# A change to a kernel

A Trainium2 kernel in raw Bass. Each change is traced through the code before it is run; then its result is given, and at the end why.

## The inputs

From the reference program:

~~~python
kernel_name = 'mk_hybrid_d1_jaxref_r4_ed8cb4'
~~~

The reference program's inputs, by name, type and shape:

~~~text
L0_attn_a_u: float32 [2, 2048, 256]
L0_attn_a_W_in: float32 [1288, 256]
L0_attn_a_conv_w: float32 [768, 4]
L0_attn_a_conv_b: float32 [768]
L0_attn_a_dt_bias: float32 [8]
L0_attn_a_A_log: float32 [8]
L0_attn_a_D: float32 [8]
L0_attn_a_norm_w: float32 [512]
L0_attn_a_W_out: float32 [256, 512]
L0_attn_b_w_qkv: float32 [3072, 256]
L0_attn_b_w_out: float32 [256, 1024]
L0_attn_b_ln_w: float32 [256]
L0_attn_b_ln_b: float32 [256]
L0_ffn_Wr: float32 [8, 256]
L0_ffn_br: float32 [8]
L0_ffn_Wl1: float32 [8, 256, 1024]
L0_ffn_bl1: float32 [8, 1024]
L0_ffn_Wl2: float32 [8, 512, 256]
L0_ffn_bl2: float32 [8, 256]
L0_ffn_biases_N: float32 [8]
~~~

## The kernel

This version passes the check below. Parts that the changes do not touch are left out, as marked.

~~~python
import concourse.bass as bass
from concourse import mybir
from contextlib import ExitStack
B, L, D = 2, 2048, 256
P = 128
NC = L // P
NQ = B * NC
KD = D // P
H, HD = 8, 64
DI = H * HD
NS = 128
CONV = DI + 2 * NS
MC = CONV // P
TAPS = 4
E, HF = 8, 512
TOPK = 2
KF = HF // P
SLOTS_T = B * L * TOPK // P + E - 1
ST = SLOTS_T + 1
AH, AD = 16, 64
AI = AH * AD
KA = AI // P
EPS = 1e-5
NTOK = B * L
# ... lines 25 to 29 left out
C_K128 = C_TOK + NQ
C_REV = C_K128 + NQ
C_PAD = C_REV + E
C_N = C_PAD + 1
def hybrid_block(nc: bass.Bass, u, w_in, conv_w, conv_b, dt_bias, a_log, d_skip, norm_w, w_mix_out,
# ... lines 35 to 39 left out
    ds = bass.ds
    ctx = ExitStack()
    with ctx:
        def sb(name, cols, dt=f32):
            return ctx.enter_context(nc.sbuf_tensor(name, [P, cols], dt))
        def sem(name):
            return ctx.enter_context(nc.semaphore(name))
        X = sb("X", NQ * D)
        KEEP = sb("KEEP", NQ * D)
        W1 = sb("W1", E * KD * 2 * HF)
        W1v = W1[:, :].rearrange("p (e k n) -> p e k n", e=E, k=KD)
        CST = sb("CST", C_N)
        WR = sb("WR", KD * E)
        STATS = sb("STATS", NQ * 6)
        MEAN, RSTD, VARE, RST2 = (sb(n, NQ) for n in ("MEAN", "RSTD", "VARE", "RST2"))
        TMP = [sb(f"TMP{i}", NQ) for i in range(3)]
# ... lines 56 to 60 left out
        PHASE = sb("PHASE", 18848)
        Xv = X[:, :].rearrange("p (q d) -> p q d", d=D)
        KEEPv = KEEP[:, :].rearrange("p (q d) -> p q d", d=D)
        STv = STATS[:, :].rearrange("p (q s) -> p q s", s=6)
        ident = CST[:, C_ID:C_ID + P]
        def carve(base):
            at = [0]
            def take(cols):
                at[0] += cols
                assert at[0] <= base.shape[1], at[0]
                return base[:, at[0] - cols:at[0]]
            return take
        BK = [ctx.enter_context(nc.psum_tensor(f"BK{i}", [P, 512], f32)) for i in range(8)]
# ... lines 74 to 77 left out
        def need(eng, s, value):
            if not isinstance(value, int) or value > 0:
                eng.wait_ge(s, value)
        class Steps:
            def __init__(self, eng, s):
                self.eng, self.s, self.n = eng, s, 0
            def __call__(self, instruction):
                instruction.then_inc(self.s, 1)
                self.n += 1
                return self.n
            def after(self, n=None):
                self.eng.wait_ge(self.s, self.n if n is None else n)
            def clear(self):
                if self.n:
                    self.after()
                    self.eng.sem_clear(self.s)
                    self.n = 0
        bar = sem("phase_done")
        bars = {}
        def barrier(eng, gp=False):
            n = bars[id(eng)] = bars.get(id(eng), 0) + 1
            eng.drain().then_inc(bar, 1)
            eng.wait_ge(bar, 5 * n)
        dve_step, act_step, pool_step, pe_step = sem("dve_step"), sem("act_step"), sem("pool_step"), sem("pe_step")
        loaded_x, loaded_small, loaded_w1, loaded_w2 = sem("loaded_x"), sem("loaded_small"), sem("loaded_w1"), sem("loaded_w2")
        stored_x, zeroed = sem("stored_x"), sem("zeroed")
        xn_dram = nc.dram_tensor("xn_dram", [NTOK + P, D], f32, kind="Internal").ap()
        acc_dram = nc.dram_tensor("acc_dram", [NTOK + P, D], f32, kind="Internal").ap()
        take = carve(PHASE)
        WIN = take(KD * 1288).rearrange("p (k n) -> p k n", k=KD)
        WOUT = take(4 * D).rearrange("p (k n) -> p k n", k=4)
        CW = take(MC * TAPS).rearrange("p (m s) -> p m s", m=MC)
        CB = take(MC)
        DTB, ALG, DSK = take(H), take(H), take(H)
        NW = take(4)
        PA, PNC, PEC, PDT, PWD, PET = (take(NQ * H) for _ in range(6))
        XB = take(MC * 2 * 131).rearrange("p (m b t) -> p m b t", m=MC, b=2)
        ACC = take(MC * 2 * P).rearrange("p (m b t) -> p m b t", m=MC, b=2)
        XC = take(MC * 2 * P).rearrange("p (m b t) -> p m b t", m=MC, b=2)
        XTS = take(2 * D).rearrange("p (k b t) -> p k b t", k=KD, b=2)
        XS, XDT, XDEC, DX, ZS, SST = (take(2 * DI).rearrange("p (b n) -> p b n", b=2) for _ in range(6))
        BT = take(2 * NS).rearrange("p (b n) -> p b n", b=2)
        Y = take(2 * DI).rearrange("p (b n) -> p b n", b=2)
        YT = take(2 * 4 * P).rearrange("p (b k t) -> p b k t", b=2, k=4)
        LM = W1[:, (E - 1) * KD * 2 * HF:].rearrange("p (b h i) -> p b h i", b=2, h=H)
        SS = take(NQ)
        ANOW = take(2 * H).rearrange("p (b h) -> p b h", b=2)
# ... lines 125 to 127 left out
        XNB0 = W1[:, (E - 1) * KD * 2 * HF:].rearrange("p (s n) -> p s n", s=4)
        XT0 = XDT
        take = carve(PHASE)
        W2 = take(E * KF * D).rearrange("p (e k n) -> p e k n", e=E, k=KF)
        B1 = take(E * 2 * HF).rearrange("p (e n) -> p e n", e=E)
        B2 = take(E * D).rearrange("p (e n) -> p e n", e=E)
        ftake = carve(KEEP)
        XG, YO = (ftake(2 * D).rearrange("p (b n) -> p b n", b=2) for _ in range(2))
        XTF = ftake(2 * D).rearrange("p (b k t) -> p b k t", b=2, k=KD)
        HA, HB, HT = (ftake(2 * HF).rearrange("p (b n) -> p b n", b=2) for _ in range(3))
        HTv = HT.rearrange("p b (k t) -> p b k t", t=P)
        def rstd_steps(dve, st, act_sq, act_done, n_call, mean, rstd, vare, extra=None):
            me, m2e, mo, m2o = STv[:, :, 1], STv[:, :, 2], STv[:, :, 4], STv[:, :, 5]
            t0, t1, t2 = (t[:, :] for t in TMP)
            a = st(dve.tensor_tensor(t0, me, mo, ALU.add))
            b = st(dve.tensor_tensor(t1, me, mo, ALU.subtract))
            c = st(dve.tensor_tensor(t2, m2e, m2o, ALU.add))
            st.after(a)
            st(dve.tensor_scalar(mean[:, :], t0, 0.5, None, ALU.mult))
            st.after()
            d = st(dve.tensor_tensor(t0, t1, t1, ALU.mult))
            st(dve.tensor_scalar(t2, t2, 1.0 / D, EPS, ALU.mult, ALU.add))
            st.after()
            st(dve.scalar_tensor_tensor(vare[:, :], t0, 0.25, t2, ALU.mult, ALU.add))
            st.after()
            root(dve, st, act_sq, act_done, n_call, vare[:, :], rstd[:, :])
        def root(dve, st, ready, done, n, v, r):
            dve.tensor_copy(TMP[0][:, :], v).then_inc(ready, 1)
            dve.wait_ge(done, n)
            st(dve.reciprocal(r, TMP[1][:, :]))
            st.after()
            st(dve.tensor_tensor(TMP[2][:, :], r, r, ALU.mult))
            st.after()
            st(dve.tensor_tensor(TMP[2][:, :], TMP[2][:, :], v, ALU.mult))
            st.after()
            st(dve.tensor_scalar(TMP[2][:, :], TMP[2][:, :], -0.5, 1.5, ALU.mult, ALU.add))
            st.after()
# ... lines 165 to 170 stand in the diff
        class Norm:
            def __init__(self, tag, xnb, xt, w8, mean, rstd, keep, store):
                self.xn, self.tr, self.xt, self.pj, self.kept = (
                    sem(f"{n}_{tag}") for n in ("normed", "transposed", "xt_ready", "projected", "kept"))
                self.st = [sem(f"normed_stored{s}_{tag}") for s in range(4 if store else 0)]
                self.xnb, self.xT, self.w8, self.mean, self.rstd = xnb, xt, w8, mean, rstd
                self.keep, self.store = keep, store
        def chunks(eng, body):
            for s in range(4):
                body(0, s)
            with eng.Fori(1, NC // 4) as i:
                for s in range(4):
                    body(i, s)
        def norm_dve(dve, N):
            def body(i, s):
                c = 4 * i + s
                need(dve, N.tr, c - 3)
                if N.store:
                    need(dve, N.st[s], 16 * i)
                for b in range(2):
                    q = 2 * c + b
                    ins = dve.tensor_scalar(N.xnb[:, s, b * D:(b + 1) * D], Xv[:, ds(q, 1), :], N.mean[:, ds(q, 1)],
                                            N.rstd[:, ds(q, 1)], ALU.subtract, ALU.mult)
                ins.then_inc(N.xn, 1)
            chunks(dve, body)
        def norm_act(act, N):
            def body(i, s):
# ... lines 198 to 201 left out
                act.wait_ge(N.tr, c + 1)
                act.activation(N.xT[:, s % 2], BK[s % 2][:, :], ACT.Copy).then_inc(N.xt, 1)
            chunks(act, body)
        def norm_pe(pe, N, dest):
            def transpose(i, s):
                c = 4 * i + s
                need(pe, N.xt, c - 1)
                pe.wait_ge(N.xn, c + 1)
                for j in range(2 * KD):
                    t = pe.transpose(BK[s % 2][:, j * P:(j + 1) * P], N.xnb[:, s, j * P:(j + 1) * P], ident)
                t.then_inc(N.tr, 1)
            def project(i, s):
                c = 4 * i + s
                pe.wait_ge(N.xt, c + 1)
                for b in range(2):
                    for k in range(KD):
                        j = b * KD + k
                        m = pe.matmul(dest[:, ds(c * 16 + b * 8, 8)], N.xT[:, s % 2, j * P:(j + 1) * P],
                                      N.w8[:, k, :], start=k == 0, stop=k == KD - 1)
                m.then_inc(N.pj, 1)
            def body(i, s):
                transpose(i, s)
                if s:
                    project(i, s - 1)
                elif not isinstance(i, int):
                    project(i - 1, 3)
            chunks(pe, body)
            project(NC // 4 - 1, 3)
        def norm_sp(sp, N):
            rows = xn_dram[0:NTOK].rearrange("(b l) d -> b l d", b=2)
            def body(i, s):
                c = 4 * i + s
                sp.wait_ge(N.xn, c + 1)
                sp.dma_start(rows[:, ds(c * P, P), :].rearrange("b p d -> p b d"),
                             N.xnb[:, s].rearrange("p (b d) -> p b d", b=2)).then_inc(N.st[s], 16)
            chunks(sp, body)
            for s in range(4):
                sp.wait_ge(N.st[s], 16 * (NC // 4))
        wdt = WIN[:, :, DI + CONV:DI + CONV + H]
        norm_a = Norm("a", XNB0, XT0, wdt, MEAN, RSTD, True, False)
        wr8 = WR[:, :].rearrange("p (k n) -> p k n", k=KD)
        M = {n: sem("mix_" + n) for n in (
# ... lines 244 to 246 left out
        R = [{n: sem(f"{n}_{f}") for n in (
            "exp_in", "exp_out", "masks", "counts", "onehot_dve", "onehot_pool", "listed", "lists", "idx",
            "gath0", "gath1", "tr", "xt", "up0", "up1", "ha", "silu", "hb", "gated", "htr", "ht", "y", "yo",
            "scat0", "scat1", "e_ready")} for f in range(2)]
        def router_scratch(base):
            t = carve(base)
            r = {}
            for n in ("SC", "W", "SBI", "EQ", "OH1", "OH2", "M12", "INC", "RK"):
                r[n] = t(NQ * E)
            for n in ("MX", "Z", "R1", "V1", "P1", "G1", "T1", "TI"):
                r[n] = t(NQ)
            r["TWO"] = t(NQ * 4)
# ... lines 259 to 262 left out
            r["CMP"] = t(E * NQ)
# ... lines 264 to 266 left out
            r["XNB"] = t(4 * 2 * D).rearrange("p (s n) -> p s n", s=4)
            r["XT"] = t(2 * 2 * D).rearrange("p (s n) -> p s n", s=2)
# ... lines 269 to 272 left out
        def route_dve(dve, st, f):
# ... lines 274 to 276 left out
            rev = repeat(CST[:, C_REV:C_REV + E], NQ)
            st(dve.tensor_tensor(v3(sc), v3(BK[2][:, 0:NQ * E]), repeat(ROUTE_B[:, 0:E], NQ), ALU.add))
            st.after()
            st(dve.tensor_reduce(g["MX"], v3(sc), AX.X, ALU.max))
            st(dve.tensor_tensor(v3(sbi), v3(sc), repeat(ROUTE_B[:, E:2 * E], NQ), ALU.add))
            st.after()
            dve.tensor_tensor(v3(w), v3(sc), spread(g["MX"], E), ALU.subtract).then_inc(r["exp_in"], 1)
# ... lines 284 to 326 left out
            last = v3(g["INC"])[:, NQ - 1, :]
            cmp3 = g["CMP"].rearrange("p (e k) -> p e k", e=E)
            st(dve.tensor_tensor(cmp3, spread(last, NQ), repeat(CST[:, C_K128:C_K128 + NQ], E), ALU.is_gt))
# ... lines 330 to 334 left out
            st(dve.tensor_tensor(g["CNT"], g["END"], g["CNT"], ALU.subtract))
            st.after()
            st(dve.tensor_scalar(g["CNT"], g["CNT"], float(P), None, ALU.mult))
            st(dve.tensor_tensor(g["INC"], g["INC"], g["RK"], ALU.subtract))
# ... lines 339 to 341 left out
            st(dve.tensor_tensor(v3(g["INC"]), v3(g["INC"]), repeat(g["CNT"], NQ), ALU.add))
            st.after()
            ti = g["TI"].bitcast(i32)
            for k in range(TOPK):
# ... lines 346 to 358 left out
                st(dve.tensor_tensor(g[f"V{k + 1}"], CST[:, C_TOK:C_TOK + NQ], row, ALU.subtract))
# ... lines 360 to 377 left out
        def onehots(eng, st, f, pool):
            g, r = G, R[f]
            def body(i):
                for at in (x for x in range(8) if (x in POOLS) == pool):
# ... lines 382 to 384 left out
                    if pool:
                        now = g["NOW"][:, 4 * s:4 * s + 4]
                        row, tile, token, gate = (now[:, j:j + 1] for j in range(4))
                        st(eng.tensor_copy(now, g["TWO"][:, ds(16 * i + 4 * s, 4)]))
                        st.after()
                    else:
                        row, tile, token, gate = (g[f"{n}{k + 1}"][:, ds(4 * i + s, 1)] for n in ("R", "P", "V", "G"))
# ... lines 392 to 399 left out
            with eng.Fori(1, NQ // 4) as i:
# ... lines 401 to 407 left out
        def route_pe(pe, f):
# ... lines 409 to 415 left out
            with pe.Fori(0, NQ // 4) as i:
                done = {True: 0, False: 0}
                for at in range(8):
                    pool = at in POOLS
                    done[pool] += 1
                    each = len(POOLS) if pool else 8 - len(POOLS)
                    pe.wait_ge(r["onehot_pool" if pool else "onehot_dve"], each * i + done[pool])
# ... lines 423 to 425 left out
        def experts(eng_name, eng, st, f, acc):
# ... lines 427 to 431 left out
            def fetch_expert(t):
                eng.load(coming, EXPERT[0:1, ds(t, 1)])
# ... lines 434 to 437 left out
            def gather(t, p):
                need(eng, r["tr"], t - 1)
                eng.wait_ge(r["idx"], 1)
                st(eng.tensor_copy(IDC[:, p:p + 1], IDX[:, ds(t, 1)]))
# ... lines 442 to 445 left out
            def scatter(t, h, p):
# ... lines 447 to 449 left out
                st(eng.tensor_copy(IDC[:, 2 + p:3 + p], IDX[:, ds(t, 1)]))
# ... lines 451 to 454 left out
            def pe_transpose(t, h, p):
                need(eng, r["xt"], t)
                eng.wait_ge(gath[p], 16 * (h + 1))
                for k in range(KD):
                    i = eng.transpose(BK[4][:, k * P:(k + 1) * P], XG[:, p, k * P:(k + 1) * P], ident)
                i.then_inc(r["tr"], 1)
            def pe_up(t, p, n):
# ... lines 462 to 464 left out
                if n == 0:
                    eng.wait_ge(r["xt"], t + 1)
                need(eng, r["hb" if n else "ha"], t - 1)
                for k in range(KD):
                    i = eng.matmul(BK[2 * p + n][:, :], XTF[:, p, k, :],
                                   W1v[:, ds(e, 1), k, n * HF:(n + 1) * HF], start=k == 0, stop=k == KD - 1)
# ... lines 471 to 479 left out
            def pe_down(t, p):
# ... lines 481 to 483 left out
                for k in range(KF):
                    i = eng.matmul(BK[6][:, 0:D], HTv[:, p, k, :], W2[:, ds(e, 1), k, :],
                                   start=k == 0, stop=k == KF - 1)
                i.then_inc(r["y"], 1)
            def act_xt(t, p):
                need(eng, r["up1"], t - 1)
                eng.wait_ge(r["tr"], t + 1)
                eng.activation(XTF[:, p], BK[4][:, 0:D], ACT.Copy).then_inc(r["xt"], 1)
# ... lines 492 to 498 left out
            def dve_hidden(t, p):
# ... lines 500 to 503 left out
                eng.tensor_tensor(HA[:, p], BK[2 * p][:, :], B1[:, ds(e, 1), 0:HF], ALU.add).then_inc(r["ha"], 1)
                eng.wait_ge(r["up1"], t + 1)
                need(eng, r["htr"], t - 1)
                eng.tensor_tensor(HB[:, p], BK[2 * p + 1][:, :], B1[:, ds(e, 1), HF:2 * HF], ALU.add
# ... lines 508 to 512 left out
            def dve_out(t, h, p):
# ... lines 514 to 516 left out
                st(eng.tensor_tensor(YO[:, p], BK[6][:, 0:D], B2[:, ds(e, 1), :], ALU.add))
                st.after()
                eng.tensor_scalar(YO[:, p], YO[:, p], GATE[:, ds(t, 1)], None, ALU.mult).then_inc(r["yo"], 1)
            def body(h, parts=(0, 1)):
                for p in parts:
# ... lines 522 to 559 left out
                    gather(t, t % 2)
                st.clear()
            if eng_name == "act":
                act_xt(0, 0)
                act_silu(0, 0)
                act_xt(1, 1)
            if eng_name == "dve":
                fetch_expert(0)
                dve_hidden(0, 0)
            body(0)
            with eng.Fori(1, SLOTS_T // 2 - 1) as h:
                body(h)
            body(SLOTS_T // 2 - 1)
            body(SLOTS_T // 2, (0,))
            if eng_name == "pool":
                eng.wait_ge(scat[0], 16 * (SLOTS_T // 2 + 1))
                eng.wait_ge(scat[1], 16 * (SLOTS_T // 2))
        take = carve(PHASE)
        WQKV = take(3 * KD * AI).rearrange("p (s k n) -> p s k n", s=3, k=KD)
# ... lines 579 to 585 stand in the diff
        SMX = take(2 * 8)
        SEX = take(2 * 2 * 8).rearrange("p (j n) -> p j n", j=2)
        SPR = take(2 * 8)
        OA = take(2 * HF).rearrange("p (b n) -> p b n", b=2)
        OT = take(2 * AI).rearrange("p (b k t) -> p b k t", b=2, k=KA)
        XR = take(2 * D).rearrange("p (b n) -> p b n", b=2)
        A = {n: sem("att_" + n) for n in (
            "w", "x", "xh", "tr", "xt", "xd", "kd", "vd", "v1", "q0", "q1", "kds", "vds", "v1s", "prod", "sin", "sexp",
            "out", "otr", "ot", "po", "x3", "mix", "x3b")}
# ... lines 595 to 604 stand in the diff
            sp.dma_start(CB, conv_b.rearrange("(m p) -> p m", p=P), allow_slow_non_contiguous=True).then_inc(loaded_small, 16)
            sp.dma_start(NW, norm_w.rearrange("(m p) -> p m", p=P), allow_slow_non_contiguous=True).then_inc(loaded_small, 16)
            for dst, src in ((DTB, dt_bias), (ALG, a_log), (DSK, d_skip), (ROUTE_B[:, 0:E], b_route),
                             (ROUTE_B[:, E:2 * E], bias_n)):
                sp.dma_start(dst, src.unsqueeze(0).broadcast_to([P, 8])).then_inc(loaded_small, 16)
            sp.dma_start(WR[:, :].rearrange("p (k n) -> p k n", k=KD),
                         w_route.rearrange("(k p) n -> p k n", p=P)).then_inc(loaded_small, 16)
            for e in range(E - 1):
                sp.dma_start(W1v[:, e], w1[e].rearrange("(k p) n -> p k n", p=P)).then_inc(loaded_w1, 16)
            barrier(sp)
            barrier(sp)
            def load_w2(n):
                sp.dma_start(W2, w2.rearrange("e (k p) n -> p e k n", p=P)).then_inc(loaded_w2, 16)
                sp.dma_start(B1, b1.unsqueeze(0).broadcast_to([P, E, 2 * HF])).then_inc(loaded_w2, 16)
                sp.dma_start(B2, b2.unsqueeze(0).broadcast_to([P, E, D])).then_inc(loaded_w2, 16)
            def store_x(dst, n):
                for b in range(2):
                    sp.dma_start(dst[b * L:(b + 1) * L, :].rearrange("(c p) d -> p c d", p=P),
                                 Xv.rearrange("p (c b) d -> p c b d", b=2)[:, :, b, :]).then_inc(stored_x, 16)
            sp.dma_start(W1v[:, E - 1], w1[E - 1].rearrange("(k p) n -> p k n", p=P)).then_inc(loaded_w1, 16)
            load_w2(0)
            barrier(sp)
            store_x(acc_dram, 0)
            norm_sp(sp, norm_f[0])
            sp.wait_ge(stored_x, 32)
# ... lines 630 to 638 stand in the diff
            for s, src in enumerate((ln_w, ln_b)):
                sp.dma_start(LNWB[:, s], src.rearrange("(k p) -> p k", p=P), allow_slow_non_contiguous=True).then_inc(A["w"], 16)
            barrier(sp)
            load_w2(1)
            store_x(out, 1)
            norm_sp(sp, norm_f[1])
            sp.wait_ge(stored_x, 64)
            barrier(sp)
            sp.wait_ge(loaded_w2, 96)
            barrier(sp)
# ... lines 649 to 658 stand in the diff
            norm_dve(dve, norm_a)
            st(dve.tensor_copy(YT[:, 0, 0], CST[:, C_MASK:C_MASK + P]))
            st.after()
            st(dve.tensor_copy(identb, CST[:, C_ID:C_ID + P]))
            st(dve.tensor_copy(maskb, YT[:, 0, 0]))
            st(dve.memset(XB[:, :, :, 0:3], 0.0))
            st(dve.memset(SST, 0.0))
            for k in range(4):
                st(dve.tensor_scalar(WOUT[:, k, :], WOUT[:, k, :], NW[:, k:k + 1], None, ALU.mult))
            x, ax, s, w, pl, rl = SP_
            v3 = lambda ap: ap.rearrange("p (q h) -> p q h", h=H)
            dve.wait_ge(norm_a.pj, NC)
            st(dve.tensor_tensor(v3(x), v3(BK[2][:, 0:NQ * H]), repeat(DTB, NQ), ALU.add))
            st.after()
            st(dve.scalar_tensor_tensor(ax, x, -1.0, x, ALU.mult, ALU.max))
            dve.tensor_scalar(rl, x, 0.0, None, ALU.max).then_inc(M["act_in"], 1)
            dve.wait_ge(M["act_out"], 1)
            st(dve.tensor_scalar(w, ax, 2.0, None, ALU.add))
            st.after()
# ... lines 678 to 694 left out
            dve.tensor_tensor(v3(PA), v3(PDT), repeat(ALG, NQ), ALU.mult).then_inc(M["act_in"], 1)
# ... lines 696 to 727 left out
            def from_state(c, b):
# ... lines 729 to 732 left out
                dve.tensor_tensor(Y[:, b].rearrange("p (h n) -> p h n", h=H),
                                  BK[0][:, :].rearrange("p (h n) -> p h n", h=H),
                                  spread(PEC[:, ds(q * 8, 8)], HD), ALU.mult).then_inc(M["y2_read"], 1)
# ... lines 736 to 753 left out
            def xdt(c, b):
# ... lines 755 to 757 left out
                dve.tensor_tensor(XDT[:, b].rearrange("p (h n) -> p h n", h=H),
                                  XS[:, b].rearrange("p (h n) -> p h n", h=H),
                                  spread(PDT[:, ds(q * 8, 8)], HD), ALU.mult).then_inc(M["xdt"], 1)
            def mixer(c, n):
                ns = {}
                def some_taps(lo, hi):
                    if n is not None:
                        taps(n, lo, hi, ns)
                if n is not None:
                    dve.wait_ge(M["taken"], 3 * n + 3)
                some_taps(0, 8)
                if c is not None:
# ... lines 770 to 775 left out
                if c is not None:
# ... lines 777 to 787 left out
            with dve.Fori(1, NC - 1) as c:
                mixer(c, c + 1)
            mixer(NC - 1, None)
            barrier(dve)
            st(dve.tensor_scalar(VARE[:, :], SS, 1.0 / DI, EPS, ALU.mult, ALU.add))
            st.after()
            root(dve, st, root_ready, root_done, 2, VARE[:, :], RST2[:, :])
            st.clear()
            with dve.Fori(0, NQ // 4) as i:
                added = [st(dve.scalar_tensor_tensor(Xv[:, ds(4 * i + j, 1), :], KEEPv[:, ds(4 * i + j, 1), :],
                                                     RST2[:, ds(4 * i + j, 1)], Xv[:, ds(4 * i + j, 1), :],
                                                     ALU.mult, ALU.add)) for j in range(4)]
                for j in range(4):
                    st.after(added[j])
                    st(dve.bn_stats(STv[:, ds(4 * i + j, 1), :], Xv[:, ds(4 * i + j, 1), :]))
                st.clear()
            rstd_steps(dve, st, root_ready, root_done, 3, MEAN, RSTD, VARE)
            st.clear()
            barrier(dve)
            norm_dve(dve, norm_f[0])
            dve.wait_ge(norm_f[0].pj, NC)
            route_dve(dve, st, 0)
            barrier(dve)
# ... lines 811 to 820 stand in the diff
            st(dve.tensor_tensor(TMP[2][:, :], TMP[2][:, :], RSTD[:, :], ALU.mult))
            st.after()
            st(dve.tensor_tensor(TMP[2][:, :], TMP[2][:, :], RSTD[:, :], ALU.mult))
            st.after()
            st(dve.tensor_scalar(VARE[:, :], TMP[2][:, :], EPS, None, ALU.add))
            st.after()
            root(dve, st, root_ready, root_done, 5, VARE[:, :], RST2[:, :])
            st(dve.tensor_tensor(RST2[:, :], RST2[:, :], RSTD[:, :], ALU.mult))
            st.clear()
            dve.wait_ge(A["w"], 96)
            def normed(c):
                for b in range(2):
                    q = 2 * c + b
# ... lines 834 to 844 stand in the diff
                    dve.wait_ge(sq, s + 1)
                    dve.tensor_tensor(PRD[:, b], BK[1 + b][:, :], KDF, ALU.mult).then_inc(A["prod"], 1)
                for b in range(2):
                    dve.wait_ge(A["prod"], 2 * s + b + 1)
                    st(dve.tensor_reduce(SCO[:, b * 8:(b + 1) * 8], PRD[:, b].rearrange("p (h n) -> p h n", h=8),
                                         AX.X, ALU.add))
                st.after()
                scale = 1.0 / 16.0
                st(dve.tensor_scalar(SMX, SCO, scale, 0.0, ALU.mult, ALU.max))
# ... lines 854 to 861 stand in the diff
                st(dve.reciprocal(SMX, SMX))
                st.after()
                st(dve.tensor_tensor(SPR, SEX[:, 0], SMX, ALU.mult))
                dve.wait_ge(A["v1s"], s + 1)
                dve.wait_ge(A["vds"], s + 1)
                st.after()
                for b in range(2):
                    need(dve, A["otr"], 2 * s + b - 1)
                    st(dve.tensor_tensor(OA[:, b].rearrange("p (h n) -> p h n", h=8),
                                         VDF.rearrange("p (h n) -> p h n", h=8),
                                         spread(SPR[:, b * 8:(b + 1) * 8], AD), ALU.mult))
                    st.after()
                    dve.tensor_tensor(OA[:, b], OA[:, b], V1S, ALU.add).then_inc(A["out"], 1)
            def residual(c):
                for b in range(2):
                    q = 2 * c + b
                    st(dve.tensor_scalar(XR[:, b], Xv[:, ds(q, 1), :], MEAN[:, ds(q, 1)], RSTD[:, ds(q, 1)],
                                         ALU.subtract, ALU.mult))
                    st.after()
                    st(dve.tensor_tensor(XR[:, b], XR[:, b], Xv[:, ds(q, 1), :], ALU.add))
                    dve.wait_ge(A["po"], 2 * c + 2)
                    st.after()
# ... lines 884 to 903 stand in the diff
            st.clear()
            barrier(dve)
            norm_dve(dve, norm_f[1])
            dve.wait_ge(norm_f[1].pj, NC)
            route_dve(dve, st, 1)
            barrier(dve)
            dve.wait_ge(loaded_w2, 96)
            experts("dve", dve, st, 1, out)
            barrier(dve)
        @block.scalar
        def _(act):
            act_root(act, 1)
            norm_act(act, norm_a)
            act.wait_ge(M["act_in"], 1)
            act.activation(SP_[1], SP_[1], ACT.Exp, scale=-1.0)
            act.activation(ALG, ALG, ACT.Exp).then_inc(M["act_out"], 1)
            act.wait_ge(M["act_in"], 3)
            act.activation(PEC, PEC, ACT.Exp)
# ... lines 922 to 940 left out
            def decays(c, b):
# ... lines 942 to 944 left out
                for h in range(H):
                    i = act.activation(LM[:, b, h], BK[3 + h // 4][:, (h % 4) * P:(h % 4 + 1) * P], ACT.Exp,
                                       bias=PNC[:, ds(q * 8 + h, 1)])
# ... lines 948 to 954 left out
            def square(c, b):
                q = 2 * c + b
                act.wait_ge(M["y"], q + 1)
                act.activation(ZS[:, b], Y[:, b], ACT.Square, accum_out=SS[:, ds(q, 1)]).then_inc(M["square"], 1)
            def po_out(c, b):
                q = 2 * c + b
                act.wait_ge(M["po"], q + 1)
                act.activation(KEEPv[:, ds(q, 1), :], BK[6][:, 256:512], ACT.Copy).then_inc(M["po_out"], 1)
# ... lines 963 to 980 left out
            def mixer(c, n):
                if n is not None:
                    pre(n)
                if c is not None:
# ... lines 985 to 993 left out
                if n is not None:
                    decays(n, 0)
                if c is not None:
# ... lines 997 to 999 left out
                if n is not None:
                    xc(n)
                st.clear()
            mixer(None, 0)
            mixer(0, 1)
            with act.Fori(1, NC - 1) as c:
                mixer(c, c + 1)
            mixer(NC - 1, None)
            po_out(NC - 1, 1)
            barrier(act)
            act_root(act, 2)
            act_root(act, 3)
            barrier(act)
            norm_act(act, norm_f[0])
            route_act(act, 0)
            barrier(act)
            experts("act", act, st, 0, acc_dram)
            barrier(act)
# ... lines 1018 to 1029 stand in the diff
            def copies(c, h):
                s = 2 * c + h
                act.wait_ge(A["kd"], s + 1)
                need(act, A["prod"], 2 * s)
                act.activation(KDF, BK[3][:, :], ACT.Copy).then_inc(A["kds"], 1)
                act.wait_ge(A["vd"], s + 1)
                need(act, A["out"], 2 * s)
                act.activation(VDF, BK[4][:, :], ACT.Copy).then_inc(A["vds"], 1)
                act.wait_ge(A["v1"], s + 1)
                act.activation(V1S, BK[5][:, :], ACT.Copy).then_inc(A["v1s"], 1)
            def exps(c, h):
                s = 2 * c + h
                act.wait_ge(A["sin"], s + 1)
                act.activation(SEX, SEX, ACT.Exp).then_inc(A["sexp"], 1)
            def transposed(c, h):
                s = 2 * c + h
                for b in range(2):
                    act.wait_ge(A["otr"], 2 * s + b + 1)
                    if h == 0:
# ... lines 1049 to 1069 stand in the diff
            norm_act(act, norm_f[1])
            route_act(act, 1)
            barrier(act)
            experts("act", act, st, 1, out)
            barrier(act)
        @block.gpsimd
        def _(pool):
            st = Steps(pool, pool_step)
            st(pool.memset(DX, 0.0))
            st.after()
            for dst in (xn_dram, acc_dram, out):
                pool.dma_start(dst[NTOK:NTOK + P, :], DX[:, 0, 0:D]).then_inc(zeroed, 16)
            pool.wait_ge(zeroed, 48)
            st.clear()
            def keep(i, s):
                c = 4 * i + s
                pool.wait_ge(norm_a.xt, c + 1)
                pool.tensor_copy(KEEPv[:, ds(2 * c, 2), :], XT0[:, s % 2].rearrange("p (b d) -> p b d", b=2)
                                 ).then_inc(norm_a.kept, 1)
            chunks(pool, keep)
            barrier(pool)
            def prepare(n):
                need(pool, M["rg"], 2 * n)
                pool.tensor_copy(ANOW.rearrange("p b h -> p (b h)"), PA[:, ds(16 * n, 16)]).then_inc(M["a_now"], 1)
                need(pool, M["z"], 2 * n)
                pool.tensor_copy(XTS, KEEPv[:, ds(2 * n, 2), :].rearrange("p b (k t) -> p k b t", k=KD)
                                 ).then_inc(M["xts"], 1)
            def state(c, b):
# ... lines 1098 to 1100 left out
                pool.tensor_tensor(s3, s3, spread(PET[:, ds(q * 8, 8)], HD), ALU.mult).then_inc(M["scaled"], 1)
            def inputs(c, b):
# ... lines 1103 to 1106 left out
                pool.tensor_tensor(XDEC[:, b].rearrange("p (h n) -> p h n", h=H), x3,
                                   spread(PWD[:, ds(q * 8, 8)], HD), ALU.mult).then_inc(M["xdec"], 1)
# ... lines 1109 to 1111 left out
            def mixer(c, n):
                if c is not None:
# ... lines 1114 to 1116 left out
                if n is not None:
# ... lines 1118 to 1120 left out
            with pool.Fori(1, NC - 1) as c:
                mixer(c, c + 1)
            mixer(NC - 1, None)
# ... lines 1124 to 1127 left out
            experts("pool", pool, st, 0, acc_dram)
# ... lines 1129 to 1135 left out
        def _(pe):
            pe.wait_ge(loaded_small, 16 * 12)
# ... lines 1138 to 1142 left out
            def xbc(n):
                need(pe, M["taken"], 3 * n)
                for m in range(MC):
                    for k in range(KD):
                        i = pe.matmul(BK[m // 2][:, (m % 2) * 256:(m % 2) * 256 + 256],
                                      WIN[:, k, DI + m * P:DI + (m + 1) * P],
                                      KEEPv[:, ds(2 * n, 2), k * P:(k + 1) * P], start=k == 0, stop=k == KD - 1)
                    if m % 2:
                        i.then_inc(M["xbc"], 1)
            def z(c, b):
# ... lines 1153 to 1155 left out
                for k in range(KD):
                    i = pe.matmul(BK[7][:, :], XTS[:, k, b, :], WIN[:, k, 0:DI], start=k == 0, stop=k == KD - 1)
# ... lines 1158 to 1220 left out
            def mixer(c, n):
                if n is not None:
                    xbc(n)
                if c is not None:
# ... lines 1225 to 1229 left out
                    if n is not None:
# ... lines 1231 to 1241 left out
                if n is not None:
                    decay(n, 0)
                if c is not None:
# ... lines 1245 to 1248 left out
            with pe.Fori(1, NC - 1) as c:
                mixer(c, c + 1)
            mixer(NC - 1, None)
            mix_out(NC - 1, 1)
            barrier(pe)
            barrier(pe)
            norm_pe(pe, norm_f[0], BK[2])
            route_pe(pe, 0)
            barrier(pe)
            pe.wait_ge(loaded_w1, 16 * E)
            pe.wait_ge(loaded_w2, 48)
            st = Steps(pe, pe_step)
            experts("pe", pe, st, 0, acc_dram)
            barrier(pe)
            pe.wait_ge(A["w"], 96)
            def heads(c):
                pe.wait_ge(A["xh"], 2 * c + 2)
                need(pe, A["xt"], c)
                need(pe, A["ot"], 4 * c - 4)
                for b in range(2):
# ... lines 1269 to 1285 stand in the diff
                s = 2 * c + h
                for b in range(2):
                    need(pe, A["ot"], 2 * s + b - 1)
                    if b == 1:
                        pe.wait_ge(A["xt"], c + 1 if h or last else c + 2)
                    pe.wait_ge(A["out"], 2 * s + b + 1)
                    for k in range(4):
                        i = pe.transpose(BK[7 - 7 * b][:, k * P:(k + 1) * P], OA[:, b, k * P:(k + 1) * P], ident)
                    i.then_inc(A["otr"], 1)
            def att_out(c):
                need(pe, A["x3"], 2 * c)
                for b in range(2):
                    pe.wait_ge(A["ot"], 4 * c + 3 + b)
                    for k in range(KA):
# ... lines 1300 to 1319 stand in the diff
            norm_pe(pe, norm_f[1], BK[2])
            route_pe(pe, 1)
            barrier(pe)
            pe.wait_ge(loaded_w2, 96)
            experts("pe", pe, st, 1, out)
            barrier(pe)
def constants():
    import numpy as np
    c = np.zeros((P, C_N), np.float32)
    i, j = np.arange(P)[:, None], np.arange(P)[None, :]
    c[:, C_ID:C_ID + P] = i == j
    c[:, C_UP:C_UP + P] = i <= j
    c[:, C_ONE:C_ONE + P] = 1
    c[:, C_US:C_US + P] = i < j
    c[:, C_IOTA:C_IOTA + P] = j
    c[:, C_MASK:C_MASK + P] = np.where(j < i, MASKED, 0)
    c[:, C_IT:C_IT + ST] = np.arange(ST)
    q = np.arange(NQ)[None, :]
    c[:, C_TOK:C_TOK + NQ] = (q % 2) * L + (q // 2) * P + i - NTOK
    c[:, C_K128:C_K128 + NQ] = P * q
# ... lines 1340 to 1342 left out
def kernel(**inputs):
# ... lines 1344 to 1349 left out
    arrays = {
        "u": a["attn_a_u"].reshape(NTOK, D),
# ... lines 1352 to 1355 left out
        "w_qkv": t(a["attn_b_w_qkv"].reshape(AH, 3, AD, D).transpose(1, 3, 0, 2)).reshape(3, D, AI),
# ... lines 1357 to 1364 left out
    args.append(nc.dram_tensor("out_0", (NTOK + P, D), _mybir.dt.float32, kind="ExternalOutput").ap())
    hybrid_block(nc, *args)
    r = _run(nc, [arrays], core_ids=[0])
    return r.results[0]["out_0"][:NTOK].reshape(B, L, D)
~~~

## The check

Each version is built for the chip and then run in the instruction-level simulator with its race detector on. The run must end, and the outputs must be finite and agree with the reference within bounds. A version can fail by a data race, a semaphore race, a deadlock, NaN or inf, wrong values, a read of memory that it has not written, or a refusal by the build. The simulator fills memory that was never written with NaN and refuses most reads of bytes that still belong to an earlier tile.

## Change 1, to the kernel above

~~~diff
--- before.py
+++ after.py
@@ -165,6 +165,18 @@
             st(dve.tensor_tensor(r, r, TMP[2][:, :], ALU.mult))
             st.after()
         root_ready, root_done = sem("root_ready"), sem("root_done")
+        def load_x(sp, src, done):
+            for b in range(2):
+                sp.dma_start(Xv.rearrange("p (c b) d -> p c b d", b=2)[:, :, b, :],
+                             src[b * L:(b + 1) * L, :].rearrange("(c p) d -> p c d", p=P)).then_inc(done, 16)
+        def stats(dve, loaded):
+            for b in range(2):
+                dve.wait_ge(loaded, 16 * (b + 1))
+                with dve.Fori(0, NC // 4) as i:
+                    for j in range(4):
+                        q = 8 * i + 2 * j + b
+                        dve.bn_stats(STv[:, ds(q, 1), :], Xv[:, ds(q, 1), :])
+            dve.drain()
         def act_root(act, n):
             act.wait_ge(root_ready, n)
             act.activation(TMP[1][:, :], TMP[0][:, :], ACT.Sqrt).then_inc(root_done, 1)
@@ -579,7 +591,7 @@
         WAO = take(KA * D).rearrange("p (k n) -> p k n", k=KA)
         LNWB = take(2 * KD).rearrange("p (s k) -> p s k", s=2)
         XH = take(2 * D).rearrange("p (b n) -> p b n", b=2)
-        XTA = take(3 * D).rearrange("p (b k t) -> p b k t", b=3, k=KD)
+        XTA = take(2 * 3 * D).rearrange("p (s b k t) -> p s b k t", s=2, b=3, k=KD)
         KDF, VDF, V1S = take(HF), take(HF), take(HF)
         PRD = take(2 * HF).rearrange("p (b n) -> p b n", b=2)
         SCO = take(2 * 8)
@@ -595,10 +607,8 @@
         block = ctx.enter_context(nc.Block())
         @block.sync
         def _(sp):
+            load_x(sp, u, loaded_x)
             sp.dma_start(CST[:, :], consts).then_inc(loaded_small, 16)
-            for b in range(2):
-                sp.dma_start(Xv.rearrange("p (c b) d -> p c b d", b=2)[:, :, b, :],
-                             u[b * L:(b + 1) * L, :].rearrange("(c p) d -> p c d", p=P)).then_inc(loaded_x, 16)
             sp.dma_start(WIN, w_in.rearrange("(k p) n -> p k n", p=P)).then_inc(loaded_small, 16)
             sp.dma_start(WOUT, w_mix_out.rearrange("(k p) n -> p k n", p=P)).then_inc(loaded_small, 16)
             sp.dma_start(CW, conv_w.rearrange("(m p) s -> p m s", p=P)).then_inc(loaded_small, 16)
@@ -630,9 +640,7 @@
             barrier(sp)
             sp.wait_ge(loaded_w2, 48)
             barrier(sp)
-            for b in range(2):
-                sp.dma_start(Xv.rearrange("p (c b) d -> p c b d", b=2)[:, :, b, :],
-                             acc_dram[b * L:(b + 1) * L, :].rearrange("(c p) d -> p c d", p=P)).then_inc(A["x"], 16)
+            load_x(sp, acc_dram, A["x"])
             for s in range(3):
                 sp.dma_start(WQKV[:, s], w_qkv[s].rearrange("(k p) n -> p k n", p=P)).then_inc(A["w"], 16)
             sp.dma_start(WAO, w_att_out.rearrange("(k p) n -> p k n", p=P)).then_inc(A["w"], 16)
@@ -649,10 +657,7 @@
         @block.vector
         def _(dve):
             st = Steps(dve, dve_step)
-            dve.wait_ge(loaded_x, 32)
-            with dve.Fori(0, NQ) as q:
-                dve.bn_stats(STv[:, ds(q, 1), :], Xv[:, ds(q, 1), :])
-            dve.drain()
+            stats(dve, loaded_x)
             rstd_steps(dve, st, root_ready, root_done, 1, MEAN, RSTD, VARE)
             st.clear()
             dve.wait_ge(loaded_small, 16 * 12)
@@ -811,10 +816,7 @@
             dve.wait_ge(loaded_w2, 48)
             experts("dve", dve, st, 0, acc_dram)
             barrier(dve)
-            dve.wait_ge(A["x"], 32)
-            with dve.Fori(0, NQ) as q:
-                dve.bn_stats(STv[:, ds(q, 1), :], Xv[:, ds(q, 1), :])
-            dve.drain()
+            stats(dve, A["x"])
             rstd_steps(dve, st, root_ready, root_done, 4, MEAN, RSTD, VARE)
             st(dve.tensor_scalar(TMP[2][:, :], VARE[:, :], -EPS, None, ALU.add))
             st.after()
@@ -834,11 +836,11 @@
                     need(dve, A["tr"], c)
                     dve.tensor_scalar(XH[:, b], Xv[:, ds(q, 1), :], MEAN[:, ds(q, 1)],
                                       RST2[:, ds(q, 1)], ALU.subtract, ALU.mult).then_inc(A["xh"], 1)
-            def difference(c):
+            def difference(c, s):
                 dve.wait_ge(A["xt"], c + 1)
-                need(dve, A["v1"], 2 * c)
-                dve.tensor_tensor(XTA[:, 2], XTA[:, 0], XTA[:, 1], ALU.subtract).then_inc(A["xd"], 1)
-            def attend(c, h, between=None):
+                need(dve, A["v1"], 2 * c - 2)
+                dve.tensor_tensor(XTA[:, s, 2], XTA[:, s, 0], XTA[:, s, 1], ALU.subtract).then_inc(A["xd"], 1)
+            def attend(c, h):
                 s = 2 * c + h
                 dve.wait_ge(A["kds"], s + 1)
                 for b, sq in enumerate((A["q0"], A["q1"])):
@@ -854,8 +856,6 @@
                 st.after()
                 st(dve.scalar_tensor_tensor(SEX[:, 0], SCO, scale, SMX, ALU.mult, ALU.subtract))
                 dve.tensor_scalar(SEX[:, 1], SMX, -1.0, None, ALU.mult).then_inc(A["sin"], 1)
-                if between is not None:
-                    difference(between)
                 dve.wait_ge(A["sexp"], s + 1)
                 st(dve.tensor_tensor(SMX, SEX[:, 0], SEX[:, 1], ALU.add))
                 st.after()
@@ -884,20 +884,23 @@
                     st(dve.tensor_tensor(Xv[:, ds(q, 1), :], XR[:, b], BK[6][:, b * D:(b + 1) * D], ALU.add))
                     st.after()
                     dve.bn_stats(STv[:, ds(q, 1), :], Xv[:, ds(q, 1), :]).then_inc(A["x3"], 1)
-            def att(c, first=False, last=False):
+            def att(c, s, first=False, last=False):
                 if not last:
                     normed(c + 1)
                 attend(c, 0)
                 if not first:
                     residual(c - 1)
-                attend(c, 1, None if last else c + 1)
+                if not last:
+                    difference(c + 1, 1 - s)
+                attend(c, 1)
                 st.clear()
             normed(0)
-            difference(0)
-            att(0, first=True)
-            with dve.Fori(1, NC - 1) as c:
-                att(c)
-            att(NC - 1, last=True)
+            difference(0, 0)
+            att(0, 0, first=True)
+            with dve.Fori(0, NC // 2 - 1) as i:
+                att(2 * i + 1, 1)
+                att(2 * i + 2, 0)
+            att(NC - 1, 1, last=True)
             residual(NC - 1)
             dve.wait_ge(A["x3"], NQ)
             rstd_steps(dve, st, root_ready, root_done, 6, MEAN, RSTD, VARE)
@@ -1018,12 +1021,12 @@
             act_root(act, 4)
             act_root(act, 5)
             act.wait_ge(A["w"], 96)
-            def heads(c):
+            def heads(c, s):
                 act.wait_ge(A["tr"], c + 1)
-                need(act, A["v1"], 2 * c)
-                need(act, A["xd"], c)
+                need(act, A["v1"], 2 * c - 2)
+                need(act, A["xd"], c - 1)
                 for k in range(KD):
-                    i = act.activation(XTA[:, 0:2, k, :],
+                    i = act.activation(XTA[:, s, 0:2, k, :],
                                        BK[0][:, :].rearrange("p (b k t) -> p b k t", b=2, k=KD)[:, :, k, :],
                                        ACT.Identity, bias=LNWB[:, 1, k:k + 1], scale=LNWB[:, 0, k:k + 1])
                 i.then_inc(A["xt"], 1)
@@ -1049,21 +1052,22 @@
                         need(act, A["po"], 2 * c)
                     act.activation(OT[:, b, 4 * h:4 * h + 4, :], BK[7 - 7 * b][:, :].rearrange("p (k t) -> p k t", k=4),
                                    ACT.Copy).then_inc(A["ot"], 1)
-            def att(c, first=False, last=False):
+            def att(c, s, first=False, last=False):
                 copies(c, 0)
                 if not first:
                     transposed(c - 1, 1)
                 exps(c, 0)
+                if not last:
+                    heads(c + 1, 1 - s)
                 copies(c, 1)
-                if not last:
-                    heads(c + 1)
                 transposed(c, 0)
                 exps(c, 1)
-            heads(0)
-            att(0, first=True)
-            with act.Fori(1, NC - 1) as c:
-                att(c)
-            att(NC - 1, last=True)
+            heads(0, 0)
+            att(0, 0, first=True)
+            with act.Fori(0, NC // 2 - 1) as i:
+                att(2 * i + 1, 1)
+                att(2 * i + 2, 0)
+            att(NC - 1, 1, last=True)
             transposed(NC - 1, 1)
             act_root(act, 6)
             barrier(act)
@@ -1269,17 +1273,17 @@
                     for k in range(KD):
                         i = pe.transpose(BK[0][:, (2 * b + k) * P:(2 * b + k + 1) * P], XH[:, b, k * P:(k + 1) * P], ident)
                 i.then_inc(A["tr"], 1)
-            def project(c, h):
+            def project(c, par, h, parts):
                 s = 2 * c + h
                 pe.wait_ge(A["xt"], c + 1)
                 for bank, lhs, w, done, free, n in ((1, 0, 0, "q0", "prod", 2 * s), (2, 1, 0, "q1", "prod", 2 * s),
                                                     (3, 2, 1, "kd", "kds", s), (4, 2, 2, "vd", "vds", s),
-                                                    (5, 1, 2, "v1", "v1s", s)):
+                                                    (5, 1, 2, "v1", "v1s", s))[parts]:
                     need(pe, A[free], n)
                     if done == "kd":
                         pe.wait_ge(A["xd"], c + 1)
                     for k in range(KD):
-                        i = pe.matmul(BK[bank][:, :], XTA[:, lhs, k, :], WQKV[:, w, k, h * HF:(h + 1) * HF],
+                        i = pe.matmul(BK[bank][:, :], XTA[:, par, lhs, k, :], WQKV[:, w, k, h * HF:(h + 1) * HF],
                                       start=k == 0, stop=k == KD - 1)
                     i.then_inc(A[done], 1)
             def transposed(c, h, last=False):
@@ -1300,20 +1304,23 @@
                         i = pe.matmul(BK[6][:, b * D:(b + 1) * D], OT[:, b, k, :], WAO[:, k, :],
                                       start=k == 0, stop=k == KA - 1)
                     i.then_inc(A["po"], 1)
-            def att(c, first=False, last=False):
-                project(c, 0)
+            def att(c, par, first=False, last=False):
+                project(c, par, 0, slice(0, 4))
                 if not first:
                     transposed(c - 1, 1)
+                project(c, par, 0, slice(4, 5))
+                if not first:
                     att_out(c - 1)
-                project(c, 1)
                 if not last:
                     heads(c + 1)
+                project(c, par, 1, slice(0, 5))
                 transposed(c, 0, last)
             heads(0)
-            att(0, first=True)
-            with pe.Fori(1, NC - 1) as c:
-                att(c)
-            att(NC - 1, last=True)
+            att(0, 0, first=True)
+            with pe.Fori(0, NC // 2 - 1) as i:
+                att(2 * i + 1, 1)
+                att(2 * i + 2, 0)
+            att(NC - 1, 1, last=True)
             transposed(NC - 1, 1)
             att_out(NC - 1)
             barrier(pe)
~~~

### Trace

1. The diff, in order.
 - `load_x` and `stats` are new helpers: two DMAs into X on one semaphore, then `bn_stats` on half b after `16 * (b + 1)`.
 - XTA grows from 768 to 1536 columns with a slot index.
 - SP calls `load_x(sp, u, loaded_x)` first and `load_x(sp, acc_dram, A["x"])` later.
 - DVE replaces both `wait_ge(..., 32)` plus loop with `stats`.
 - `difference` takes a slot, waits v1 at 2c-2, and moves from inside `attend` to after `residual`.
 - The att loops on DVE, ACT and PE run two chunks per trip.
 - ACT `heads` takes a slot, looser waits, and an earlier place.
 - PE `project` is split; v1 of h=0 follows `transposed(c-1, 1)`, and `heads(c+1)` precedes `project(c, par, 1, ...)`.

2. Space in PHASE, in columns: 6144 + 2048 + 4 + 512 + 1536 + 1536 + 1024 + 80 + 1024 + 2048 + 512 = 16468, under 18848. `XTA[:, s, 0:2, k, :]` is [P,2,128], like the bank 0 view. The operands stay legal.

3. Loop coverage: NC = 16, so `Fori(0, 7)` gives c = 1..14, with 0 and 15 outside. Slots are c mod 2: att(0, 0), odd 1, even 0, att(15, 1). `heads(c + 1, 1 - s)` agrees. In `stats`, q = 8i+2j+b for i 0..3 and j 0..3 covers q = b, b+2, ..., 30+b: all 32 across both halves.

4. Can ACT `heads(c+1)` overwrite an XTA slot still read? It waits v1 ≥ 2(c+1)-2 = 2c. PE gives v1 = 2c at the end of `project(c-1, h=1)`; v1 is the last of the five entries, and the Trainium skill on TensorE states that matmuls complete in program order, so every earlier read of that slot is done. The DVE read by `difference(c-1)` is covered by xd ≥ c. For c = 5: v1 ≥ 10, xd ≥ 5, slot 0, last used by chunk 4. That closes it.

5. Does `difference(c+1)` overwrite index 2 too soon? It waits xt ≥ c+2 and v1 ≥ 2c, and the kd and vd matmuls of chunk c-1 precede that v1. PE then waits xd ≥ c+1 before kd of chunk c, with vd behind it in the queue. Safe.

6. Bank 0 is shared by XH transposes and OA transposes with b = 1. In att(c), `transposed(c-1, 1)` waits only xt ≥ c, though ACT reads `heads(c)` at xt = c+1. The preceding `project(c, par, 0, slice(0, 4))` has `wait_ge(A["xt"], c + 1)`, which supplies the order. `heads(c+1)` waits ot ≥ 4c, the ACT copy of (c-1, 1, b=1). `transposed(c, 0)` waits xt ≥ c+2, or c+1 for the last. Bank 0 is ordered.

7. Bank 7: `need(ot, 2s-1)` is the previous b=0 copy. Bank 6: `att_out(c-1)` needs x3 ≥ 2(c-1), and residual waits po ≥ 2c, both halves. Bank 5: v1 needs v1s ≥ s. Each has its line.

8. Can the new order deadlock? Middle trip, c = 5.
 - PE banks 1-4 need prod 20 and kds, vds 10, all from chunk 4.
 - PE `transposed(4, 1)` needs out 19, 20 and ot 17, 18, all from DVE and ACT work of att(4). Then v1 for s = 10.
 - ACT `copies(5, 0)` finishes, then its `transposed(4, 1)` raises ot to 20.
 - PE `att_out(4)` needs ot 19, 20 and x3 8, met by residual(3) in DVE att(4).
 - PE `heads(6)` needs xh 14, from `normed(6)` at the start of DVE att(5), and xt 6, ot 20.
 - ACT `exps(5, 0)` needs sin 11, which DVE sends after kds 11 and q0, q1. ACT `heads(6)` needs tr 7, which does not depend on DVE residual.
 - DVE residual(4) waits po 10; `difference(6)` waits xt 7.
 - PE `project(5, 1)` needs prod 22 and kds 11. ACT `copies(5, 1)` needs out 22, sent by DVE `attend(5, 0)` before residual.
 No cycle appears. First trip: zero or negative needs are skipped or are waits at 0, as v1 ≥ 4i at i = 0. Last trip: no heads, difference or normed, and `transposed(15, 0, last)` asks xt ≥ 16, which exists.

9. Does moving `difference` disturb DVE neighbours? It touches only XTA, and its inputs come from ACT under xt. `st.clear()` still ends every att, before the next chunk, with n reset, so two atts per trip keep equal counts.

10. Now `load_x` with `stats`. SP issues
 `sp.dma_start(Xv...[:, :, b, :], ...).then_inc(done, 16)`
for b = 0 and b = 1, with no wait between, on one semaphore. DVE then does `dve.wait_ge(loaded, 16 * (b + 1))`: at b = 0 it waits for 16. Is 16 necessarily the first DMA? The Trainium skill page "DMA: Bandwidth & Descriptors" says that each engine posts its own +1 as its share lands, that completion is not FIFO per issuing engine, and that with two DMAs in flight on one semaphore a wait for 16·(k+1) can pass before DMA k has landed. Concretely: 15 engines finish b = 0, one lags, and one engine that finished both adds its b = 1 increment, giving 15 + 1 = 16 with part of half 0 missing. Total possible is 32, so the value 16 identifies no DMA.

11. Does another line order it? At the start nothing stands between `load_x` and the DVE wait; the barrier comes later. The old wait was 32, the full sum of both DMAs, and was unambiguous. Are partial waits used in the other printed loads? loaded_small waits 16*12 for 12 DMAs, A["w"] 96 for 6, zeroed 48 for 3, loaded_w2 48 and 96 with a full wait on 48 in between, and norm stores use a semaphore per slot. Only the new wait asks for part of a concurrent sum. The fault repeats with A["x"], after the first expert phase.

12. Consequence: `bn_stats` for q = 0, 2, 4... may read X while DMA b = 0 still writes it. The same fault is both an ambiguous wait and an unordered read; the wait is its source and is met at the first `wait_ge(loaded_x, 16)`. In a run with orderly DMA timing the values would likely be right, so a race report is likelier than NaN or wrong values.

13. Weighing: the XTA double buffer, bank 0 sharing and queue order all close. The half-count wait on a shared DMA semaphore does not, and it is the kernel's first DVE wait. The forecast is a semaphore race; a plain data race on X is second.

Verdict before the run: it fails with a semaphore race (chance of passing: 9 in 100).

### Result

The version failed with a semaphore race.

~~~text
SemaphoreRace: DVE (I-238) waits for semaphore $105 loaded_x >= 16, which can be met by SP (I-52) (incremented it to 16) and also by SP (I-53) (incremented it to 32): on hardware the wait may pass after either.
~~~

## Trying a fix

Step 10 found this fault. I-52 and I-53 are the b = 0 and b = 1 DMAs of `load_x`, both raising `loaded_x`; the DVE wait I-238 is `wait_ge(loaded, 16 * (b + 1))` at b = 0. Each half needs its own semaphore, for the `acc_dram` load too.

~~~diff
--- before.py
+++ after.py
@@ -169,8 +169,8 @@
             for b in range(2):
                 sp.dma_start(Xv.rearrange("p (c b) d -> p c b d", b=2)[:, :, b, :],
-                             src[b * L:(b + 1) * L, :].rearrange("(c p) d -> p c d", p=P)).then_inc(done, 16)
-        def stats(dve, loaded):
+                             src[b * L:(b + 1) * L, :].rearrange("(c p) d -> p c d", p=P)).then_inc(done[b], 16)
+        def stats(dve, loaded, n):
             for b in range(2):
-                dve.wait_ge(loaded, 16 * (b + 1))
+                dve.wait_ge(loaded[b], 16 * n)
                 with dve.Fori(0, NC // 4) as i:
                     for j in range(4):
@@ -608,5 +608,5 @@
         @block.sync
         def _(sp):
-            load_x(sp, u, loaded_x)
+            load_x(sp, u, (loaded_x, A["x"]))
             sp.dma_start(CST[:, :], consts).then_inc(loaded_small, 16)
             sp.dma_start(WIN, w_in.rearrange("(k p) n -> p k n", p=P)).then_inc(loaded_small, 16)
@@ -641,5 +641,5 @@
             sp.wait_ge(loaded_w2, 48)
             barrier(sp)
-            load_x(sp, acc_dram, A["x"])
+            load_x(sp, acc_dram, (loaded_x, A["x"]))
             for s in range(3):
                 sp.dma_start(WQKV[:, s], w_qkv[s].rearrange("(k p) n -> p k n", p=P)).then_inc(A["w"], 16)
@@ -658,5 +658,5 @@
         def _(dve):
             st = Steps(dve, dve_step)
-            stats(dve, loaded_x)
+            stats(dve, (loaded_x, A["x"]), 1)
             rstd_steps(dve, st, root_ready, root_done, 1, MEAN, RSTD, VARE)
             st.clear()
@@ -817,5 +817,5 @@
             experts("dve", dve, st, 0, acc_dram)
             barrier(dve)
-            stats(dve, A["x"])
+            stats(dve, (loaded_x, A["x"]), 2)
             rstd_steps(dve, st, root_ready, root_done, 4, MEAN, RSTD, VARE)
             st(dve.tensor_scalar(TMP[2][:, :], VARE[:, :], -EPS, None, ALU.add))
~~~

Each of `loaded_x` and `A["x"]` now counts one half: 16 after the first load, 32 after the second. The second load is issued behind barriers that follow both DVE waits for 16, so no increment is ambiguous, and no semaphore is added. A left-out wait on either name would be the new risk, as would a fault in the reordered attention code that the early stop hid. The trace closed steps 4 to 9, so passing is likely. Chance of passing: 85 in 100.

The patched version passed the check.

The run confirms that the five hunks together pass; the patched version was not run on a chip. The patch cures the fault: each wait now counts the full sum of the DMAs issued so far on its half's semaphore. It adds no wait and gives up no part of the change. "Each half needs its own semaphore" says too much: a wait on the SP queue between the two DMAs would also separate them, at the cost of their overlap.

## Why change 1 failed

The deciding rule is on the Trainium skill's page "DMA: Bandwidth & Descriptors": for a DMA spread over 16 engines, as both of these are, each step of the semaphore is one engine's completion, so a part of the sum of two such DMAs in flight together names neither. Before the change the wait for 32, the full sum, protected these lines. A chip could be harmed: `bn_stats` could read stale X; the page reports stale partitions in one such trn2 program.

The trace in hindsight. The verdict was right, and step 10 decided it; step 11 showed that no other line orders the wait.

Step 8 holds false words: "ACT `heads(6)` needs tr 7, which does not depend on DVE residual". The count tr 7 comes from PE `heads(6)`, which follows `att_out(4)` and its x3 8, from residual(3). It does not depend on residual(4), so no cycle follows. Step 8 also gives "v1 ≥ 4i at i = 0" as a wait at 0, but the v1 waits of `heads` and `difference` inside the loops are for 4i + 2 and 4i + 4; a wait that is 0 at i = 0 is the one for x3 ≥ 4i in `att_out(2 * i)`.

The pass of the patched version settles the doubts on XTA slots, banks 0, 5, 6, 7 and deadlock for the simulator only.

To carry over. When a wait asks for only a part of what the DMAs on its semaphore will add, check each increment that the wait does not count. It must be ordered after the wait, or after the increments that the wait counts; if it is ordered after neither, the partial count identifies no DMA.
